# A change to a kernel

A Trainium2 kernel in Tile for eight cores. Each change is traced through the code before it is run; then its result is given, and at the end why.

## The inputs

From the reference program:

~~~python
kernel_name = 'mk_adj_preln_d4_adj_r2_d4028e'
~~~

The reference program's inputs, by name, type and shape, before any split over the cores:

~~~text
x: bfloat16 [3327, 256]
adj: bfloat16 [3327, 3327]
L0_gnn_W: bfloat16 [256, 256]
L0_gnn_a: bfloat16 [512, 1]
L0_gnn_wtrans: bfloat16 [512, 256]
L1_gnn_W: bfloat16 [256, 256]
L1_gnn_b: bfloat16 [256]
L2_gnn_weight: bfloat16 [256, 256]
L3_gnn_t: bfloat16 [1]
L3_gnn_weight: bfloat16 [256, 256]
~~~

## The kernel

This version passes the check below.

~~~python
from contextlib import ExitStack
from concourse import bass, mybir
from concourse.masks import make_identity
ALU = mybir.AluOpType
ACT = mybir.ActivationFunctionType
AX = mybir.AxisListType
BF = mybir.dt.bfloat16
F32 = mybir.dt.float32
I32 = mybir.dt.int32
N = 3327
D = 256
OWN = 416
NT = 4
SZ = [112, 112, 96, 96]
OFF = [0, 112, 224, 320]
KN = [7, 7, 6, 6]
K0 = [0, 7, 14, 20]
NK = 26
TAIL = 12
SH = 2
RING = 6
PW = 416 + SH
EPS = 1e-5
GROUPS = [list(range(8))]
def input_shard_spec():
    return {}
def kernel(tc, ins, outs):
    nc = tc.nc
    x, adj, out = ins["x"], ins["adj"], outs[0]
    with (
        tc.sbuf_pool(name="sb", bufs=1) as sb,
        tc.sbuf_pool(name="wk", bufs=2) as wk,
        tc.psum_pool(name="ps", bufs=1) as ps,
    ):
        def acc_tile(t, shape, dt, nm):
            return ps.tile(shape, dt, name=nm, tag=f"acc{t}")
        def z_tile(shape, dt, nm):
            return ps.tile(shape, dt, name=nm, tag="z", bufs=2)
        def m_tile(shape, dt, nm):
            return ps.tile(shape, dt, name=nm, tag="m", bufs=2)
        def load_rows(eng, pid, dst, src, f, t, between=None, body_=True, tail_=True):
            body = bass.AP(src, 0, [[NK * f, 128], [f, NK - 1], [1, f]])
            kn = KN[t] - (t == 3)
            rows = body[bass.ds(pid * 16, 16), K0[t]:K0[t] + kn, :].rearrange("p a f -> a p f")
            if body_:
                eng.dma_start(out=dst[0:16 * kn, t, 0:f], in_=rows)
            if t == 3 and tail_:
                tail = bass.AP(src, (NK - 1) * f, [[NK * f, 127], [1, f]])
                last = (pid * OWN + (OWN - 1)) % N
                eng.dma_start(out=dst[80:95, t, 0:f], in_=tail[bass.ds(pid * 16, 15), :])
                if between is not None:
                    between()
                eng.dma_start(out=dst[95:96, t, 0:f], in_=src[bass.ds(last, 1), :])
        front = ExitStack()
        front.enter_context(tc.manual_schedule())
        class Exchange:
            def __init__(self, dst, w):
                self.dst, self.w = dst, w
                self.es = ExitStack()
                self.cc = self.es.enter_context(tc.collective(replica_groups=GROUPS, shared_outs=[dst[:]], sems=NT))
                self.inc = [0] * NT
            def view(self, t):
                return self.dst[:, K0[t]:K0[t] + KN[t], 0:self.w]
            def send(self, t, src):
                self.inc[t] = self.cc.remote_dma_broadcast_einops(
                    self.view(t), src[:SZ[t], 0:self.w], remote_sem=self.cc.sems[t],
                    repeat="R (a p) f -> S (R p) a f", sizes={"p": 16})
            def wait(self, t):
                self.cc.wait_inc(self.cc.sems[t], self.inc[t], acquire=[self.view(t)])
            def close(self):
                self.es.close()
        W0 = sb.tile([128, 2, D], BF, name="W0")
        abc = sb.tile([128, 2, D], BF, name="abc")
        xin = sb.tile([128, NT, D], BF, name="xin")
        A = sb.tile([128, NT, 3328], BF, name="A")
        idf = sb.tile([128, 128], F32, name="idf")
        idb = sb.tile([128, 128], BF, name="idb")
        epst = sb.tile([128, 1], F32, name="epst")
        m1t = sb.tile([128, 1], F32, name="m1t")
        onesW = sb.tile([128, 34], BF, name="onesW")
        onesA, onesR = onesW[:, 2:34], onesW[:, 0:32]
        U2B = sb.tile([128, NK, 32], BF, name="U2B")
        c128 = sb.tile([128, 128], BF, name="c128")
        sel = sb.tile([128, 3], F32, name="sel")
        mv = sb.tile([128, NT, 2], F32, name="mv")
        wh1 = sb.tile([128, NT], F32, name="wh1")
        T = sb.tile([128, NK, OWN], BF, name="T")
        PM = sb.tile([128, 2 * NK + RING, PW], BF, name="PM")
        MP, MM = PM[:, 0:NK], PM[:, NK:2 * NK]
        PX = sb.tile([128, NK + RING, OWN], BF, name="PX")
        rxA = sb.tile([128, NK, D + 2], BF, name="rxA")
        rxB = sb.tile([128, NK, D], BF, name="rxB")
        hM = sb.tile([128, NK, D], BF, name="hM")
        warm = hM[:, 0:2, :].rearrange("p k f -> p (k f)")
        nc.vector.memset(warm, 0.0)
        nc.gpsimd.memset(A[:, 0, N:N + 1], 0.0)
        nc.vector.memset(A[64:128, 3, N:N + 1], 0.0)
        nc.scalar.dma_start(out=W0[:], in_=ins["L0_gnn_W"][:, :].rearrange("(b p) f -> p b f", p=128))
        nc.scalar.dma_start(out=abc[:], in_=ins["L0_gnn_a"][:, :].rearrange("(w f) o -> (o w) f", w=2).partition_broadcast(128))
        nc.scalar.preload_act_table_set("natural_log_exp_and_others")
        pid_s = nc.sync.partition_id()
        pid_a = nc.scalar.partition_id()
        pid_g = nc.gpsimd.partition_id()
        load_rows(nc.sync, pid_s, xin, x, D, 0)
        load_rows(nc.sync, pid_s, A, adj, N, 0)
        load_rows(nc.gpsimd, pid_g, xin, x, D, 1)
        make_identity(nc, idf[:])
        load_rows(nc.scalar, pid_a, xin, x, D, 2)
        load_rows(nc.scalar, pid_a, xin, x, D, 3)
        ex = Exchange(rxA, D + 2)
        def keep_warm(n, src, w):
            for _ in range(n):
                nc.tensor.matmul(w[:], lhsT=src[:, 0:128], rhs=src, start=True, stop=True)
        hot = acc_tile(3, [128, 416], F32, "warmup")
        keep_warm(7, warm[:, 0:416], hot)
        nc.vector.memset(c128[:], 1.0 / 128)
        nc.vector.memset(epst[:], EPS)
        nc.vector.memset(m1t[:], -1.0)
        nc.vector.memset(onesW[:], 0.0)
        nc.vector.memset(onesW[:, 2:3], 1.0)
        nc.vector.memset(mv[:], 1.0)
        nc.gpsimd.memset(wh1[:], 0.0)
        nc.gpsimd.memset(U2B[:], 0.0)
        nc.gpsimd.memset(MP[:, :, 0:1], 1.0)
        nc.gpsimd.memset(A[:, 1:3, N:N + 1], 0.0)
        for t in (1, 2):
            load_rows(nc.sync, pid_s, A, adj, N, t)
        load_rows(nc.sync, pid_s, A, adj, N, 3, body_=False)
        nc.gpsimd.memset(MP[:, :, 1:2], 0.0)
        nc.gpsimd.affine_select(out=MP[:, NK - 1, 0:1], in_=MP[:, NK - 1, 0:1], compare_op=ALU.is_ge, fill=0.0, base=126, pattern=[[0, 1]], channel_multiplier=-1)
        def cols(t):
            return slice(SH + OFF[t], SH + OFF[t] + SZ[t])
        trs = {}
        def transposes(t, tj, tag):
            s = SZ[t]
            At = A[:s, t, :].rearrange("i (P k) -> i k P", k=NK)
            alloc = {"z": z_tile, "m": m_tile}.get(tag) or (lambda *a: acc_tile(tag, *a))
            pt = alloc([128, KN[tj], s], BF, f"tr{t}_{tj}")
            for a in range(KN[tj]):
                nc.tensor.matmul(pt[:, a, :], lhsT=At[:, K0[tj] + a, :], rhs=idb[:s, :s], is_transpose=True, start=True, stop=True)
            trs[t, tj] = pt
        def evac(t, tj, act=False):
            dst = T[:, K0[tj]:K0[tj] + KN[tj], OFF[t]:OFF[t] + SZ[t]]
            if act:
                nc.scalar.copy(dst, trs[t, tj][:])
            else:
                nc.vector.tensor_copy(dst, trs[t, tj][:])
        def mask(t, tj, eng=None):
            ks = slice(K0[tj], K0[tj] + KN[tj])
            (eng or nc.vector).tensor_scalar(out=MP[:, ks, cols(t)], in0=T[:, ks, OFF[t]:OFF[t] + SZ[t]], scalar1=0.0, scalar2=None, op0=ALU.is_gt)
        def strip_sum(pd, c, first, final, ones, src):
            nc.tensor.matmul(pd[32 * c:32 * c + 32, :], lhsT=ones, rhs=src, start=first, stop=final, tile_position=(0, 32 * c), skip_group_check=True)
        def stat(t):
            st = wk.tile([128, 6], F32, name="st")
            nc.vector.bn_stats(out=st[:SZ[t]], in_=xin[:SZ[t], t, :])
            nc.vector.bn_aggr(out=mv[:SZ[t], t, :], in_=st[:SZ[t]])
        lnv = sb.tile([128, NT], F32, name="lnv")
        rstd = sb.tile([128, NT], F32, name="rstd")
        nmr = sb.tile([128, NT], F32, name="nmr")
        mine0 = sb.tile([128, NT, D + 2], BF, name="mine0")
        own2 = sb.tile([128, NT], F32, name="own2")
        wab = sb.tile([128, 2, D], F32, name="wab")
        def inv_std(p):
            nc.scalar.activation(out=lnv[:, p], in_=mv[:, p, 1], func=ACT.Ln, bias=epst[:])
            nc.scalar.activation(out=rstd[:, p], in_=lnv[:, p], func=ACT.Exp, scale=-0.5)
        def shift(p):
            nc.vector.scalar_tensor_tensor(out=nmr[:, p], in0=mv[:, p, 0], scalar=-1.0, in1=rstd[:, p], op0=ALU.mult, op1=ALU.mult)
        def h0(t):
            s = SZ[t]
            nc.scalar.activation(out=mine0[:s, t, 0:D], in_=xin[:s, t, :], func=ACT.Relu, scale=rstd[:s, t:t + 1], bias=nmr[:s, t:t + 1])
        def dot(t, w, out):
            s = SZ[t]
            junk = wk.tile([128, D], F32, name="junk")
            nc.vector.tensor_tensor_reduce(out=junk[:s], in0=mine0[:s, t, 0:D], in1=wab[:s, w, :], scale=1.0, scalar=0.0, op0=ALU.mult, op1=ALU.add, accum_out=out[:s, t:t + 1])
        def split(p, s):
            hi, lo = mine0[:s, p, D], mine0[:s, p, D + 1]
            nc.vector.tensor_copy(hi, own2[:s, p])
            nc.vector.tensor_tensor(out=lo, in0=own2[:s, p], in1=hi, op=ALU.subtract)
        LO, HI = slice(0, 2), slice(2, 4)
        nc.vector.tensor_copy(idb[:], idf[:])
        W0T = wk.tile([128, 2, D], BF, name="W0T", tag="junk")
        acb = wk.tile([128, 4, 128], BF, name="acb", tag="junk")
        pt0 = m_tile([128, 2, D], BF, "pt0")
        for ob in range(2):
            for ib in range(2):
                nc.tensor.matmul(pt0[:, ob, ib * 128:(ib + 1) * 128], lhsT=W0[:, ib, ob * 128:(ob + 1) * 128], rhs=idb[:], is_transpose=True, start=True, stop=True)
        pa = m_tile([128, 4, 128], F32, "pa")
        for w in range(2):
            for b in range(2):
                nc.tensor.matmul(pa[:, 2 * w + b, :], lhsT=abc[:, w, b * 128:(b + 1) * 128], rhs=c128[:], start=True, stop=True)
        keep_warm(3, warm[:, 0:416], hot)
        nc.vector.tensor_copy(W0T[:], pt0[:])
        nc.scalar.copy(acb[:], pa[:])
        pws = {}
        for w in (1, 0):
            pws[w] = m_tile([128, D], F32, "pw")
            for b in range(2):
                nc.tensor.matmul(pws[w][:], lhsT=acb[:, 2 * w + b, :], rhs=W0T[:, b, :], start=(b == 0), stop=(b == 1))
        pcw = z_tile([128, 2, 2], F32, "pcw")
        for ib in range(2):
            for w in range(2):
                for b in range(2):
                    nc.tensor.matmul(pcw[:, ib, w:w + 1], lhsT=W0T[:, b, ib * 128:(ib + 1) * 128], rhs=acb[:, 2 * w + b, 0:1], start=(b == 0), stop=(b == 1))
        wacb = sb.tile([128, 2, 2], BF, name="wacb")
        def norms():
            for w in range(2):
                for b in range(2):
                    wcol = wacb[:, b, w:w + 1]
                    nc.tensor.matmul(pn[:, w:w + 1], lhsT=wcol.to_broadcast([128, 128]), rhs=wcol, start=(w == 0 and b == 0), stop=(b == 1), skip_group_check=True)
        pn = z_tile([128, 2], F32, "pn")
        nrm = sb.tile([128, 2], F32, name="nrm")
        lim = sb.tile([128, 1], F32, name="lim")
        fast = sb.tile([128, 1], F32, name="fast")
        sc = sb.tile([128, 1], F32, name="sc")
        fl = sb.tile([1, 1], I32, name="fl")
        xr = sb.tile([128, NT, D], F32, name="xr")
        Wt = sb.tile([128, 4, D], BF, name="Wt")
        w1bc = sb.tile([128, OWN], F32, name="w1bc")
        rho = sb.tile([128, OWN], BF, name="rho")
        def own_scores(t):
            s = SZ[t]
            nc.tensor.matmul(pb[:, OFF[t]:OFF[t] + s], lhsT=wh1[:s, t:t + 1].to_broadcast([s, 128]), rhs=idf[:s, :s], start=True, stop=True)
        stat(0), stat(1)
        inv_std(LO)
        nc.scalar.copy(wab[:, 1, :], pws[1][:])
        shift(LO)
        nc.vector.tensor_copy(wacb[:], pcw[:])
        keep_warm(2, warm[:, 0:416], hot)
        norms()
        for tj in range(4):
            transposes(0, tj, tj)
        h0(0)
        nc.scalar.copy(wab[:, 0, :], pws[0][:])
        h0(1)
        stat(2)
        stat(3)
        dot(0, 1, own2)
        dot(1, 1, own2)
        inv_std(HI)
        shift(HI)
        split(slice(0, 1), 112)
        h0(2), h0(3)
        ex.send(0, mine0[:, 0])
        nc.gpsimd.memset(A[0:64, 3, N:N + 1], 0.0)
        load_rows(nc.sync, pid_s, A, adj, N, 3, tail_=False)
        evac(0, 0, True)
        transposes(1, 0, "z")
        evac(1, 0, True)
        transposes(1, 1, "z")
        dot(0, 0, wh1)
        dot(1, 0, wh1)
        pb = m_tile([128, OWN], F32, "pb")
        own_scores(0)
        own_scores(1)
        nc.vector.tensor_copy(nrm[:], pn[:])
        nc.vector.scalar_tensor_tensor(out=lim[:], in0=nrm[:, 0:1], scalar=0.64, in1=nrm[:, 1:2], op0=ALU.mult, op1=ALU.add)
        nc.vector.tensor_scalar(out=fast[:], in0=lim[:], scalar1=9.4, scalar2=None, op0=ALU.is_le)
        dot(2, 0, wh1)
        nc.vector.tensor_scalar(out=fl[:], in0=fast[0:1], scalar1=0.5, scalar2=None, op0=ALU.is_lt)
        nc.vector.tensor_scalar(out=sc[:], in0=fast[:], scalar1=-0.2, scalar2=None, op0=ALU.mult)
        dot(3, 0, wh1)
        own_scores(2)
        own_scores(3)
        dot(2, 1, own2)
        dot(3, 1, own2)
        split(slice(1, 2), 112)
        split(HI, 96)
        mask(0, 0, nc.gpsimd)
        ex.send(1, mine0[:, 1])
        ex.send(2, mine0[:, 2])
        ex.send(3, mine0[:, 3])
        nc.gpsimd.memset(Wt[:, 0, 0:2], 0.0)
        evac(0, 1, True)
        transposes(2, 0, 0)
        nc.scalar.activation(out=rho[:], in_=pb[:], func=ACT.Exp, scale=0.8)
        nc.scalar.copy(w1bc[:], pb[:])
        evac(0, 2, True)
        evac(0, 3, True)
        mask(1, 0)
        evac(2, 0)
        mask(2, 0)
        transposes(2, 1, "z")
        nc.vector.tensor_reduce(out=sel[:], in_=idf[:].rearrange("p (c m) -> p m c", m=32)[:, 0:3, :], axis=AX.X, op=ALU.add)
        mask(0, 1)
        for t in range(NT):
            ex.wait(t)
        ex.close()
        flag = nc.values_load(fl[0:1, 0:1], min_val=0, max_val=1)
        with tc.If(flag > 0):
            Ef = rxB[:].rearrange("p k f -> p (k f)").bitcast(F32)
            Xf = hM[:].rearrange("p k f -> p (k f)").bitcast(F32)
            X = Xf.rearrange("p (P k) -> p P k", k=NK)
            E3 = Ef.rearrange("p (k P) -> p k P", k=NK)
            wh2s = sb.tile([128, NK], F32, name="wh2s")
            ext = sb.tile([128, 2, NT], F32, name="ext")
            top = sb.tile([128, 2, NT], F32, name="top")
            nc.vector.tensor_tensor(out=wh2s[:], in0=rxA[:, :, D], in1=rxA[:, :, D + 1], op=ALU.add)
            nc.vector.tensor_tensor(out=E3, in0=idf[:].unsqueeze(1).to_broadcast([128, NK, 128]), in1=wh2s[:].unsqueeze(2).to_broadcast([128, NK, 128]), op=ALU.mult)
            for k in range(0, NK, 4):
                n = min(4, NK - k)
                pz = acc_tile(k // 4 % 2, [128, 4, 128], F32, "pz")
                nc.tensor.matmul(pz[:, 0:n, :].rearrange("p k P -> p (k P)"), lhsT=m1t[:].to_broadcast([128, 128]), rhs=Ef[:, 128 * k:128 * (k + n)], start=True, stop=True)
                nc.scalar.activation(out=X[:, :, k:k + n].rearrange("p P k -> p k P"), in_=pz[:, 0:n, :], func=ACT.Copy, scale=-1.0)
            nc.vector.memset(ext[:], 0.0)
            for t in range(NT):
                s = SZ[t]
                for w in range(2):
                    nc.vector.tensor_scalar(out=Ef[:s], in0=A[:s, t, :], scalar1=0.0, scalar2=1.0, op0=ALU.is_gt, op1=ALU.subtract)
                    nc.vector.scalar_tensor_tensor(out=Ef[:s], in0=Ef[:s], scalar=1e30, in1=Xf[:s], op0=ALU.mult, op1=(ALU.add, ALU.subtract)[w])
                    nc.vector.tensor_reduce(out=ext[:s, w, t:t + 1], in_=Ef[:s], axis=AX.X, op=ALU.max)
            for w in range(2):
                nc.vector.tensor_tensor(out=ext[:, w], in0=wh1[:], in1=ext[:, w], op=(ALU.add, ALU.subtract)[w])
                nc.vector.scalar_tensor_tensor(out=top[:, w], in0=ext[:, w], scalar=0.2, in1=ext[:, w], op0=ALU.mult, op1=ALU.max)
            pts = []
            for w in range(2):
                pt = acc_tile(2 + w, [128, OWN], F32, "pt")
                for t in range(NT):
                    s = SZ[t]
                    nc.tensor.matmul(pt[:, OFF[t]:OFF[t] + s], lhsT=top[:s, w, t:t + 1].to_broadcast([s, 128]), rhs=idf[:s, :s], start=True, stop=True)
                pts.append(pt)
            for k in range(0, NK, 8):
                n = min(8, NK - k)
                full = [128, n, OWN]
                Eg = Ef[:, 0:n * OWN].rearrange("p (k i) -> p k i", i=OWN)
                Xg = Xf[:, 0:n * OWN].rearrange("p (k i) -> p k i", i=OWN)
                nc.vector.tensor_tensor(out=Eg, in0=w1bc[:].unsqueeze(1).to_broadcast(full), in1=wh2s[:, k:k + n].unsqueeze(2).to_broadcast(full), op=ALU.add)
                nc.vector.scalar_tensor_tensor(out=Eg, in0=Eg, scalar=0.2, in1=Eg, op0=ALU.mult, op1=ALU.max)
                for w, dst in ((0, PX[:, k:k + n, :]), (1, MM[:, k:k + n, SH:])):
                    nc.vector.tensor_tensor(out=Xg, in0=Eg, in1=pts[w][:].unsqueeze(1).to_broadcast(full), op=ALU.subtract)
                    nc.vector.tensor_scalar(out=Xg, in0=Xg, scalar1=(1.0, -1.0)[w], scalar2=0.0, op0=ALU.mult, op1=ALU.min)
                    nc.scalar.activation(out=dst, in_=Xg, func=ACT.Exp)
        nc.sync.dma_start(out=Wt[:], in_=ins["L0_gnn_wtrans"][:, :].rearrange("(b p) f -> p b f", p=128))
        W1 = sb.tile([128, 2, D], BF, name="W1")
        nc.sync.dma_start(out=W1[:], in_=ins["L1_gnn_W"][:, :].rearrange("(b p) f -> p b f", p=128))
        W2r = sb.tile([128, 2, D], BF, name="W2r")
        nc.sync.dma_start(out=W2r[:], in_=ins["L2_gnn_weight"][:, :].rearrange("(b p) f -> p b f", p=128))
        W3 = sb.tile([128, 2, D], BF, name="W3")
        nc.sync.dma_start(out=W3[:], in_=ins["L3_gnn_weight"][:, :].rearrange("(b p) f -> p b f", p=128))
        b1 = sb.tile([128, D], BF, name="b1")
        nc.sync.dma_start(out=b1[:], in_=ins["L1_gnn_b"][:].unsqueeze(0).partition_broadcast(128))
        tsb = sb.tile([128, 1], BF, name="tsb")
        nc.sync.dma_start(out=tsb[:], in_=ins["L3_gnn_t"][:].unsqueeze(0).partition_broadcast(128))
        def spread(pd):
            ds = [wk.tile([128, 224], F32, name=f"ds{h}", bufs=1) for h in range(2)]
            nc.vector.tensor_copy(ds[0][:], pd[:, 0:224])
            nc.scalar.copy(ds[1][:, 0:192], pd[:, 224:OWN])
            return ds
        def to_columns(ds):
            pr = m_tile([128, NT, 3], F32, "pr")
            for t in range(NT):
                o = OFF[t] % 224
                nc.tensor.matmul(pr[:SZ[t], t, :], lhsT=ds[t // 2][:, o:o + SZ[t]], rhs=sel[:], start=True, stop=True)
            return pr
        def collect(pr, res):
            nc.vector.tensor_copy(res[:112, 0:2, :], pr[:112, 0:2, :])
            nc.vector.tensor_copy(res[:96, 2:4, :], pr[:96, 2:4, :])
        dsum = sb.tile([128, NT, 3], F32, name="dsum")
        dis = sb.tile([128, NT], F32, name="dis")
        lnd = sb.tile([128, NT], F32, name="lnd")
        neg = sb.tile([128, NT], F32, name="neg")
        rec = sb.tile([128, NT, 2], F32, name="rec")
        emp = sb.tile([128, NT], F32, name="emp")
        sg2 = sb.tile([128, 2, D], BF, name="sg2")
        W2 = sb.tile([128, 2, D], BF, name="W2")
        Wd = sb.tile([128, 2, D], BF, name="Wd")
        ts = sb.tile([128, 1], F32, name="ts")
        omt = sb.tile([128, 1], F32, name="omt")
        own1 = sb.tile([128, 16], F32, name="own1")
        cb = sb.tile([128, D], BF, name="cb")
        nc.gpsimd.memset(dsum[:], 1.0)
        accs = [acc_tile(t, [128, 4, SZ[t] + (SH if t == 0 else 0)], F32, f"y{t}") for t in range(NT)]
        Y0 = [SH, 0, 0, 0]
        def att(k, t):
            s = SZ[t]
            for sg, P, h in ((0, MP, rxA), (1, MM, hM)):
                lo = 0 if (t == 0 and sg == 0) else Y0[t]
                for b in range(2):
                    nc.tensor.matmul(accs[t][:, 2 * sg + b, lo:Y0[t] + s], lhsT=h[:, k, b * 128:(b + 1) * 128], rhs=P[:, k, SH + OFF[t] - Y0[t] + lo:SH + OFF[t] + s], start=(k == 0 and b == 0 and sg == 0), stop=(k == NK - 1), skip_group_check=True)
        wh2 = sb.tile([128, NK], F32, name="wh2")
        nw2 = sb.tile([128, NK], F32, name="nw2")
        v1 = sb.tile([128, NK], F32, name="v1")
        v2 = sb.tile([128, NK], F32, name="v2")
        u2 = sb.tile([128, NK], F32, name="u2")
        def factors(ks):
            nc.vector.tensor_tensor(out=wh2[:, ks], in0=rxA[:, ks, D], in1=rxA[:, ks, D + 1], op=ALU.add)
            nc.vector.tensor_scalar(out=nw2[:, ks], in0=wh2[:, ks], scalar1=-0.8, scalar2=None, op0=ALU.mult)
            nc.scalar.activation(out=u2[:, ks], in_=wh2[:, ks], func=ACT.Exp, scale=sc[:])
            nc.scalar.activation(out=v1[:, ks], in_=wh2[:, ks], func=ACT.Exp)
            nc.scalar.activation(out=v2[:, ks], in_=wh2[:, ks], func=ACT.Exp, scale=0.2)
        def sum_weights(ks):
            nc.gpsimd.tensor_copy(U2B[:, ks, 1], u2[:, ks])
        def scores(k0):
            for k in (k0, k0 + 1):
                nc.scalar.activation(out=PM[:, 2 * NK + k % RING, SH:], in_=w1bc[:], func=ACT.Exp, scale=-0.8, bias=nw2[:, k:k + 1])
        def scaled(k0):
            for k in (k0, k0 + 1):
                if k % 3 == 2 and k > 6:
                    nc.scalar.activation(out=hM[:, k, :], in_=rxA[:, k, 0:D], func=ACT.Copy, scale=u2[:, k:k + 1])
                else:
                    nc.gpsimd.tensor_scalar(out=hM[:, k, :], in0=rxA[:, k, 0:D], scalar1=u2[:, k:k + 1], scalar2=None, op0=ALU.mult)
        def positive(k):
            nc.vector.tensor_scalar(out=PX[:, NK + k % RING, :], in0=rho[:], scalar1=v1[:, k:k + 1], scalar2=v2[:, k:k + 1], op0=ALU.mult, op1=ALU.max)
        def row_sums(k0):
            for d in range(2):
                strip_sum(pdd, d, False, k0 == NK - 2, onesA, MP[:, k0 + d, SH:])
            for d in range(2):
                strip_sum(pdd, 2 + d, False, k0 == NK - 2, U2B[:, k0 + d, :], MM[:, k0 + d, SH:])
        def degrees(ks, lo=0, hi=OWN):
            for k in ks:
                strip_sum(pdd[:, lo:hi], k % 4, k < 4 and lo == 0, False, onesR, T[:, k, lo:hi])
        pdd = m_tile([128, OWN], F32, "pdd")
        keep_warm(10, T[:, 0, 0:D], pdd[:, 0:D])
        degrees(range(7), 0, OFF[3])
        transposes(3, 0, "m")
        late = {4: ((2, 1), (3, 1)), 10: ((3, 2),), 14: ((2, 3),), 16: ((3, 3),)}
        pool = {0: (1, 1), 6: (1, 2), 8: (2, 2), 12: (1, 3)}
        back = {0: ((1, 1), (2, 1)), 2: ((3, 1),), 4: ((1, 2),), 6: ((2, 2),), 8: ((3, 2),), 10: ((1, 3),), 12: ((2, 3),), 14: ((3, 3),)}
        forth = {0: ((1, 2),), 2: ((2, 2),), 4: ((3, 2),), 6: ((1, 3),), 8: ((2, 3),), 10: ((3, 3),)}
        sums = {2: (0, 2), 10: (4, 6, 8, 10), 16: (12, 14, 16), 22: (18, 20, 22)}
        def negative(k, n, lo=0, hi=OWN):
            slot = k % RING
            nc.vector.tensor_tensor(out=MM[:, k:k + n, SH + lo:SH + hi], in0=PM[:, bass.ds(flag * (k - NK - slot) + (2 * NK + slot), n), SH + lo:SH + hi], in1=MP[:, k:k + n, SH + lo:SH + hi], op=ALU.min)
        def masked(k, n, lo=0, hi=OWN):
            slot = k % RING
            nc.vector.tensor_tensor(out=MP[:, k:k + n, SH + lo:SH + hi], in0=PX[:, bass.ds(flag * (k - NK - slot) + (NK + slot), n), lo:hi], in1=MP[:, k:k + n, SH + lo:SH + hi], op=ALU.mult)
        factors(slice(0, 7))
        mask(0, 2)
        mask(0, 3)
        scores(0)
        positive(0), positive(1)
        scaled(0)
        sum_weights(slice(0, 7))
        evac(3, 0, True)
        for k0 in range(0, NK, 2):
            if k0 == 0:
                for k in (0, 1):
                    negative(k, 1, 0, OFF[3])
                    masked(k, 1, 0, OFF[3])
                    for t in range(3):
                        att(k, t)
                mask(3, 0)
                negative(0, 2, OFF[3])
                masked(0, 2, OFF[3])
            else:
                negative(k0, 2)
            if k0 == 2:
                masked(k0, 2)
            if k0 + 2 < NK:
                scores(k0 + 2)
                scaled(k0 + 2)
                positive(k0 + 2), positive(k0 + 3)
            if k0 > 2:
                masked(k0, 2)
            if k0 == 2:
                factors(slice(7, NK))
                sum_weights(slice(7, NK))
            for t, tj in late.get(k0, ()):
                mask(t, tj)
            for p in back.get(k0, ()):
                evac(*p, True)
            if k0 in pool:
                mask(*pool[k0], nc.gpsimd)
            if k0 == NK - 2:
                row_sums(k0)
                ds = spread(pdd)
                for t in range(2):
                    att(k0, t), att(k0 + 1, t)
                continue
            for k in (k0, k0 + 1):
                for t in (3,) if k0 == 0 else range(NT if k0 < NK - TAIL else 2):
                    att(k, t)
            if k0 == 0:
                degrees(range(7), OFF[3], OWN)
                transposes(3, 1, "m")
            for k in sums.get(k0, ()):
                row_sums(k)
            for p in forth.get(k0, ()):
                transposes(*p, "z")
            if k0 == 10:
                degrees(range(7, 19))
            if k0 == 16:
                degrees(range(19, NK))
            if k0 == 22:
                nc.scalar.mul(Wt[:, 2:4, :], Wt[:, 2:4, :], -1.0)
                nc.scalar.activation(out=sg2[:], in_=W2r[:], func=ACT.Sign)
        nc.gpsimd.tensor_tensor(out=Wd[:], in0=Wt[:, 0:2, :], in1=Wt[:, 2:4, :], op=ALU.add)
        def less1(t):
            nc.gpsimd.tensor_scalar(out=xr[:SZ[t], t, :], in0=xin[:SZ[t], t, :], scalar1=1.0, scalar2=None, op0=ALU.subtract)
        less1(0)
        less1(1)
        def stats(t):
            s = SZ[t]
            st = wk.tile([128, 6], F32, name="st")
            nc.vector.bn_stats(out=st[:s], in_=xr[:s, t, :])
            nc.vector.bn_aggr(out=mv[:s, t, :], in_=st[:s])
        def inv_norm(t, bias):
            s = SZ[t]
            lv = wk.tile([128, 2], F32, name="lv", bufs=4)
            nc.scalar.activation(out=lv[:s, 0:1], in_=mv[:s, t, 1:2], func=ACT.Ln, bias=epst[:s])
            kw = {} if bias is None else {"bias": bias}
            nc.scalar.activation(out=lv[:s, 1:2], in_=lv[:s, 0:1], func=ACT.Exp, scale=-0.5, **kw)
            return lv[:s, 1:2]
        def centre(t, eng):
            s = SZ[t]
            q = wk.tile([128, D], F32, name="q")
            eng.tensor_scalar(out=q[:s], in0=xr[:s, t, :], scalar1=mv[:s, t, 0:1], scalar2=0.0, op0=ALU.subtract, op1=ALU.max)
            return q
        def scale_to(t, q, r, dst):
            nc.vector.tensor_scalar(out=dst, in0=q[:SZ[t]], scalar1=r, scalar2=None, op0=ALU.mult)
        def outgoing(nm):
            return wk.tile([128, D], BF, name=nm, tag="mine", bufs=8)
        class Layer:
            def __init__(self, nm, rx, adjT=T, apart=False):
                self.adjT, self.apart = adjT, apart
                self.ac = []
                for t in range(NT):
                    a = acc_tile(t, [128, 2, 112], F32, f"{nm}{t}")
                    b = m_tile([128, 112], F32, f"{nm}{t}b") if apart and t == 3 else a[:, 1]
                    self.ac.append((a[:, 0], b, a))
                self.rx, self.seen, self.yt = rx, set(), {}
            def passes(self, tj, *tiles, halves=((0, 1),), part=slice(None)):
                for ti in tiles:
                    s = SZ[ti]
                    for bs in halves:
                        for k in range(K0[tj], K0[tj] + KN[tj])[part]:
                            for b in bs:
                                bank = ti, b if self.ac[ti][1].tensor is not self.ac[ti][0].tensor else 0
                                nc.tensor.matmul(self.ac[ti][b][:, :s], lhsT=self.rx[:, k, b * 128:(b + 1) * 128], rhs=self.adjT[:, k, OFF[ti]:OFF[ti] + s], start=(bank not in self.seen), stop=(k == NK - 1), skip_group_check=True)
                                self.seen.add(bank)
            def take(self, t):
                s = SZ[t]
                if self.apart and t == 3:
                    ya = wk.tile([128, 112], BF, name="ya")
                    yb = wk.tile([128, 112], BF, name="yb")
                    nc.scalar.copy(ya[:, :s], self.ac[t][0][:, :s])
                    nc.vector.tensor_copy(yb[:, :s], self.ac[t][1][:, :s])
                    self.yt[t] = ya, yb
                else:
                    yt = wk.tile([128, 4, 112], BF, name="yt")
                    nc.scalar.copy(yt[:, 0:2, :s], self.ac[t][2][:, :, :s])
                    self.yt[t] = yt[:, 0], yt[:, 1]
            def project(self, t, W):
                s = SZ[t]
                z = z_tile([128, D], F32, "z")
                for b in range(2):
                    nc.tensor.matmul(z[:s, :], lhsT=self.yt[t][b][:, :s], rhs=W[:, b, :], start=(b == 0), stop=(b == 1))
                return z
        zs, yts, us, ezs, lvs, dgs, sts, qs = {}, {}, {}, {}, {}, {}, {}, {}
        def tail0(t, ks):
            for k in ks:
                att(k, t)
        def take0(t):
            s, y0 = SZ[t], Y0[t]
            yt = wk.tile([128, 4, 112], BF, name="yt")
            if t == 0:
                nc.scalar.copy(yt[:, 2:4, :s], accs[t][:, 2:4, y0:y0 + s])
                nc.vector.tensor_copy(yt[:, 0:2, :s], accs[t][:, 0:2, y0:y0 + s])
            else:
                nc.scalar.copy(yt[:, :, :s], accs[t][:, :, y0:y0 + s])
            yts[t] = yt
        def project0(t):
            s, yt = SZ[t], yts[t]
            z = z_tile([128, 2, D], F32, "z0")
            for sg in (1, 0):
                for b in range(2):
                    nc.tensor.matmul(z[:s, sg, :], lhsT=yt[:, 2 * sg + b, :s], rhs=Wt[:, 2 * sg + b, :], start=(b == 0 and sg == 1), stop=(b == 1 and sg == 1), skip_group_check=True)
            zs[t] = z
        def add_mean(t):
            s = SZ[t]
            nc.tensor.matmul(zs[t][:s, 0, :], lhsT=dgs[t][:s, :s], rhs=cb[:s, :], start=False, stop=True, skip_group_check=True)
        def shift0(t):
            s = SZ[t]
            u = wk.tile([128, D], F32, name="u", tag="u")
            nc.scalar.activation(out=u[:s], in_=zs[t][:s, 0, :], func=ACT.Identity, scale=rec[:s, t, 0:1], bias=1.0)
            us[t] = u
        def weigh0(t):
            s = SZ[t]
            nc.vector.scalar_tensor_tensor(out=us[t][:s], in0=zs[t][:s, 1, :], scalar=rec[:s, t, 1:2], in1=us[t][:s], op0=ALU.mult, op1=ALU.add)
        def exp0(t):
            s = SZ[t]
            ez = wk.tile([128, D], F32, name="ez")
            nc.scalar.activation(out=ez[:s], in_=us[t][:s], func=ACT.Exp, bias=m1t[:s])
            ezs[t] = ez
        def elu0(t):
            s, u = SZ[t], us[t]
            nc.vector.scalar_tensor_tensor(out=u[:s], in0=ezs[t][:s], scalar=1.0, in1=u[:s], op0=ALU.min, op1=ALU.max)
        def add0(t):
            s, u = SZ[t], us[t]
            nc.vector.tensor_tensor(out=xr[:s, t, :], in0=u[:s], in1=xr[:s, t, :], op=ALU.add)
        def bn0(t):
            sts[t] = wk.tile([128, 6], F32, name="st")
            nc.vector.bn_stats(out=sts[t][:SZ[t]], in_=xr[:SZ[t], t, :])
        def aggr0(t):
            s = SZ[t]
            nc.vector.bn_aggr(out=mv[:s, t, :], in_=sts[t][:s])
        def inv0(t):
            s = SZ[t]
            lvs[t] = inv_norm(t, lnd[:s, t:t + 1])
        def centre0(t):
            qs[t] = centre(t, nc.vector)
        def final0(t):
            m = outgoing("mine1")
            if t == 1:
                nc.scalar.activation(out=m[:SZ[t], :], in_=qs[t][:SZ[t]], func=ACT.Copy, scale=lvs[t])
            else:
                scale_to(t, qs[t], lvs[t], m[:SZ[t], :])
            ex.send(t, m)
        ex = Exchange(rxB, D)
        hm = wk.tile([128, 2], BF, name="hm")
        nc.vector.tensor_scalar(out=hm[:], in0=accs[0][:, 0:2, 0], scalar1=1.0 / N, scalar2=None, op0=ALU.mult)
        tail = [range(k, k + 4) for k in range(NK - TAIL, NK, 4)]
        take0(0)
        prd = to_columns(ds)
        pc = m_tile([128, D], F32, "pc")
        for b in range(2):
            nc.tensor.matmul(pc[:], lhsT=hm[:, b:b + 1].to_broadcast([128, 128]), rhs=Wd[:, b, :], start=(b == 0), stop=(b == 1))
        nc.scalar.copy(cb[:], pc[:])
        project0(0)
        tail0(2, tail[0][:2])
        collect(prd, dsum)
        nc.vector.tensor_scalar(out=emp[:], in0=dsum[:, :, 0], scalar1=0.0, scalar2=None, op0=ALU.is_equal)
        nc.vector.scalar_tensor_tensor(out=rec[:], in0=dsum[:, :, 0:2], scalar=0.0, in1=dsum[:, :, 0:2], op0=ALU.is_equal, op1=ALU.add)
        for t in range(NT):
            s = SZ[t]
            dgs[t] = wk.tile([128, 112], BF, name="dg", bufs=4)
            (nc.gpsimd if t else nc.vector).tensor_scalar(out=dgs[t][:s, :s], in0=idb[:s, :s], scalar1=emp[:s, t:t + 1], scalar2=None, op0=ALU.mult)
        less1(2)
        less1(3)
        nc.gpsimd.tensor_copy(ts[:], tsb[:])
        nc.gpsimd.tensor_scalar(out=omt[:], in0=ts[:], scalar1=-1.0, scalar2=1.0, op0=ALU.mult, op1=ALU.add)
        nc.gpsimd.tensor_scalar(out=own1[:], in0=idf[:, bass.ds(pid_g * 16, 16)], scalar1=omt[:], scalar2=None, op0=ALU.mult)
        nc.vector.reciprocal(rec[:], rec[:])
        take0(1)
        add_mean(0)
        tail0(2, tail[0][2:])
        tail0(2, tail[1])
        project0(1)
        shift0(0)
        nc.vector.tensor_scalar(out=lnd[:], in0=dsum[:, :, 2], scalar1=1e-30, scalar2=None, op0=ALU.max)
        nc.vector.tensor_scalar(out=neg[:], in0=dsum[:, :, 2], scalar1=0.0, scalar2=-1e30, op0=ALU.is_le, op1=ALU.mult)
        weigh0(0)
        add_mean(1)
        tail0(2, tail[2])
        exp0(0)
        shift0(1)
        nc.scalar.activation(out=lnd[:], in_=lnd[:], func=ACT.Ln)
        elu0(0)
        add0(0)
        bn0(0)
        aggr0(0)
        weigh0(1)
        nc.vector.scalar_tensor_tensor(out=lnd[:], in0=lnd[:], scalar=-0.5, in1=neg[:], op0=ALU.mult, op1=ALU.add)
        take0(2)
        tail0(3, tail[0])
        tail0(3, tail[1])
        inv0(0)
        exp0(1)
        centre0(0)
        final0(0)
        elu0(1)
        add0(1)
        project0(2)
        add_mean(2)
        tail0(3, tail[2])
        shift0(2)
        weigh0(2)
        take0(3)
        exp0(2)
        bn0(1)
        aggr0(1)
        inv0(1)
        elu0(2)
        centre0(1)
        add0(2)
        pw2 = m_tile([128, 2, D], BF, "pw2")
        for ob in range(2):
            for db in range(2):
                nc.tensor.matmul(pw2[:, db, ob * 128:(ob + 1) * 128], lhsT=sg2[:, ob, db * 128:(db + 1) * 128], rhs=idb[:], is_transpose=True, start=True, stop=True)
        project0(3)
        add_mean(3)
        shift0(3)
        final0(1)
        bn0(2)
        aggr0(2)
        inv0(2)
        weigh0(3)
        centre0(2)
        exp0(3)
        ex.wait(0)
        a1 = Layer("a1", rxB)
        a1.passes(0, 0)
        final0(2)
        elu0(3)
        add0(3)
        bn0(3)
        aggr0(3)
        inv0(3)
        centre0(3)
        final0(3)
        nc.scalar.activation(out=dis[:], in_=lnd[:], func=ACT.Exp)
        nc.scalar.copy(W2[:], pw2[:])
        for t in range(1, NT):
            ex.wait(t)
        ex.close()
        ex1 = Exchange(rxA, D)
        def finish1(t):
            s = SZ[t]
            z = a1.project(t, W1)
            zz = wk.tile([128, D], F32, name="zz", tag="u")
            nc.vector.scalar_tensor_tensor(out=zz[:s], in0=z[:s], scalar=dis[:s, t:t + 1], in1=b1[:s], op0=ALU.mult, op1=ALU.add)
            total = wk.tile([128, 1], F32, name="total")
            nc.vector.scalar_tensor_tensor(out=xr[:s, t, :], in0=zz[:s], scalar=0.0, in1=xr[:s, t, :], op0=ALU.max, op1=ALU.add, accum_out=total[:s])
            m = outgoing("mine2")
            nc.vector.tensor_scalar(out=m[:s, :], in0=xr[:s, t, :], scalar1=float(D), scalar2=total[:s], op0=ALU.mult, op1=ALU.is_gt)
            ex1.send(t, m)
        a1.passes(0, 1, 2, 3)
        a1.passes(1, 0, 1, 2)
        a1.passes(2, 0, 1)
        a1.passes(1, 3, part=slice(0, 2))
        a1.passes(3, 0)
        a1.take(0)
        a1.passes(3, 1)
        finish1(0)
        a1.take(1)
        a1.passes(2, 2)
        finish1(1)
        a1.passes(1, 3, part=slice(2, 7))
        a1.passes(3, 2)
        a1.take(2)
        a1.passes(2, 3)
        finish1(2)
        a1.passes(3, 3)
        a1.take(3)
        ex1.wait(0)
        a2 = Layer("a2", rxA)
        a2.passes(0, 0)
        finish1(3)
        for t in range(1, NT):
            ex1.wait(t)
        ex1.close()
        ex2 = Exchange(rxB, D)
        TI = PX[:, 0:NK]
        for t in range(NT):
            ks = slice(K0[t], K0[t] + KN[t])
            nc.vector.tensor_scalar(out=TI[:, ks, :], in0=T[:, ks, :], scalar1=ts[:], scalar2=None, op0=ALU.mult)
        diag = bass.AP(PX.tensor, TI.offset, [list(TI.ap[0]), [OWN + 16, NK], [1, 16]])
        nc.vector.tensor_tensor(out=diag, in0=diag, in1=own1[:].unsqueeze(1).to_broadcast([128, NK, 16]), op=ALU.add)
        def finish2(t):
            s = SZ[t]
            z = a2.project(t, W2)
            nc.vector.scalar_tensor_tensor(out=xr[:s, t, :], in0=z[:s], scalar=0.0, in1=xr[:s, t, :], op0=ALU.max, op1=ALU.add)
            stats(t)
        def send2(t):
            m = outgoing("mine3")
            r = inv_norm(t, None)
            scale_to(t, centre(t, nc.vector), r, m[:SZ[t], :])
            ex2.send(t, m)
        a2.passes(0, 1)
        a2.passes(1, 0, 1)
        a2.passes(2, 0, 1)
        a2.passes(0, 2)
        a2.passes(3, 0)
        a2.take(0)
        a2.passes(3, 1)
        finish2(0)
        a2.take(1)
        send2(0)
        a2.passes(1, 2)
        finish2(1)
        a2.passes(2, 2)
        a2.passes(3, 2)
        a2.take(2)
        send2(1)
        a2.passes(0, 3)
        finish2(2)
        a2.passes(1, 3)
        a2.passes(2, 3)
        a2.passes(3, 3)
        a2.take(3)
        send2(2)
        ex2.wait(0)
        a3 = Layer("a3", rxB, TI, True)
        a3.passes(0, 0)
        finish2(3)
        send2(3)
        for t in range(1, NT):
            ex2.wait(t)
        ex2.close()
        ex3 = Exchange(rxA, D)
        def finish3(t):
            s = SZ[t]
            z = a3.project(t, W3)
            m = outgoing("mine4")
            nc.vector.tensor_tensor(out=m[:s, :], in0=z[:s], in1=xr[:s, t, :], op=ALU.add)
            ex3.send(t, m)
        a3.passes(1, 0)
        a3.passes(0, 1)
        a3.passes(1, 1)
        a3.passes(2, 0, 1)
        a3.passes(3, 0)
        a3.take(0)
        a3.passes(3, 1)
        finish3(0)
        a3.take(1)
        a3.passes(0, 2)
        finish3(1)
        for tj in range(1, 4):
            a3.passes(tj, 2)
        a3.take(2)
        a3.passes(0, 3)
        finish3(2)
        for b in range(2):
            for tj in range(1, 4):
                a3.passes(tj, 3, halves=((b,),))
        a3.take(3)
        finish3(3)
        for t in range(NT):
            ex3.wait(t)
        ex3.close()
        body = bass.AP(out, 0, [[NK * D, 128], [D, NK - 1], [1, D]])
        for t in range(NT):
            kn = KN[t] - (t == 3)
            (nc.gpsimd if t == 2 else nc.sync).dma_start(out=body[:, K0[t]:K0[t] + kn, :], in_=rxA[:, K0[t]:K0[t] + kn, 0:D])
        tail = bass.AP(out, (NK - 1) * D, [[NK * D, 127], [1, D]])
        nc.sync.dma_start(out=tail, in_=rxA[:127, NK - 1, 0:D])
        front.close()
~~~

## The check

Each version is built for the chip and then run in the instruction-level simulator with its race detector on. The run must end, and the outputs must be finite and agree with the reference within bounds. A version can fail by a data race, a semaphore race, a deadlock, NaN or inf, wrong values, a read of memory that it has not written, or a refusal by the build. The simulator fills memory that was never written with NaN and refuses most reads of bytes that still belong to an earlier tile. Tile gives a tile its slot at its first write; tiles of one tag take their slots in the order in which the code first writes them, while other ready work may be reordered; a deadlock over slots is found when the kernel is built.

## Change 1, to the kernel above

~~~diff
--- before.py
+++ after.py
@@ -271,17 +271,11 @@
         ex.send(3, mine0[:, 3])
         nc.gpsimd.memset(Wt[:, 0, 0:2], 0.0)
         evac(0, 1, True)
-        transposes(2, 0, 0)
+        transposes(2, 0, "z")
         nc.scalar.activation(out=rho[:], in_=pb[:], func=ACT.Exp, scale=0.8)
         nc.scalar.copy(w1bc[:], pb[:])
         evac(0, 2, True)
-        evac(0, 3, True)
         mask(1, 0)
-        evac(2, 0)
-        mask(2, 0)
-        transposes(2, 1, "z")
-        nc.vector.tensor_reduce(out=sel[:], in_=idf[:].rearrange("p (c m) -> p m c", m=32)[:, 0:3, :], axis=AX.X, op=ALU.add)
-        mask(0, 1)
         for t in range(NT):
             ex.wait(t)
         ex.close()
@@ -313,7 +307,7 @@
                 nc.vector.scalar_tensor_tensor(out=top[:, w], in0=ext[:, w], scalar=0.2, in1=ext[:, w], op0=ALU.mult, op1=ALU.max)
             pts = []
             for w in range(2):
-                pt = acc_tile(2 + w, [128, OWN], F32, "pt")
+                pt = acc_tile(1 + w, [128, OWN], F32, "pt")
                 for t in range(NT):
                     s = SZ[t]
                     nc.tensor.matmul(pt[:, OFF[t]:OFF[t] + s], lhsT=top[:s, w, t:t + 1].to_broadcast([s, 128]), rhs=idf[:s, :s], start=True, stop=True)
@@ -409,10 +403,14 @@
             for k in ks:
                 strip_sum(pdd[:, lo:hi], k % 4, k < 4 and lo == 0, False, onesR, T[:, k, lo:hi])
         pdd = m_tile([128, OWN], F32, "pdd")
-        keep_warm(10, T[:, 0, 0:D], pdd[:, 0:D])
+        factors(slice(0, 7))
+        evac(2, 0)
+        mask(2, 0)
+        keep_warm(6, rxA[:, 0, 0:D], pdd[:, 0:D])
+        transposes(2, 1, "z")
         degrees(range(7), 0, OFF[3])
         transposes(3, 0, "m")
-        late = {4: ((2, 1), (3, 1)), 10: ((3, 2),), 14: ((2, 3),), 16: ((3, 3),)}
+        late = {0: ((0, 1),), 4: ((2, 1), (3, 1)), 10: ((3, 2),), 12: ((0, 2),), 14: ((2, 3),), 16: ((3, 3),), 18: ((0, 3),)}
         pool = {0: (1, 1), 6: (1, 2), 8: (2, 2), 12: (1, 3)}
         back = {0: ((1, 1), (2, 1)), 2: ((3, 1),), 4: ((1, 2),), 6: ((2, 2),), 8: ((3, 2),), 10: ((1, 3),), 12: ((2, 3),), 14: ((3, 3),)}
         forth = {0: ((1, 2),), 2: ((2, 2),), 4: ((3, 2),), 6: ((1, 3),), 8: ((2, 3),), 10: ((3, 3),)}
@@ -423,13 +421,12 @@
         def masked(k, n, lo=0, hi=OWN):
             slot = k % RING
             nc.vector.tensor_tensor(out=MP[:, k:k + n, SH + lo:SH + hi], in0=PX[:, bass.ds(flag * (k - NK - slot) + (NK + slot), n), lo:hi], in1=MP[:, k:k + n, SH + lo:SH + hi], op=ALU.mult)
-        factors(slice(0, 7))
-        mask(0, 2)
-        mask(0, 3)
         scores(0)
         positive(0), positive(1)
         scaled(0)
+        nc.vector.tensor_reduce(out=sel[:], in_=idf[:].rearrange("p (c m) -> p m c", m=32)[:, 0:3, :], axis=AX.X, op=ALU.add)
         sum_weights(slice(0, 7))
+        evac(0, 3, True)
         evac(3, 0, True)
         for k0 in range(0, NK, 2):
             if k0 == 0:
~~~

### Trace

1. Hunks in order.
 - (a) `transposes(2, 0, ...)` moves from PSUM tag acc0 to tag z (bufs=2). Before the exchange waits, `evac(0, 3)`, `evac(2, 0)`, `mask(2, 0)`, `transposes(2, 1, "z")`, the `sel` reduce and `mask(0, 1)` go.
 - (b) In the `tc.If`, `pt` moves from acc2/acc3 to acc1/acc2.
 - (c) After `pdd`, `factors`, `evac(2, 0)`, `mask(2, 0)`, a 6-fold `keep_warm` on rxA and `transposes(2, 1, "z")` appear. `late` gains (0,1) at 0, (0,2) at 12 and (0,3) at 18.
 - (d) The old `factors`, `mask(0, 2)` and `mask(0, 3)` go; `sel` and `evac(0, 3, True)` come before `evac(3, 0, True)`.

2. Slots of tag z. First writes: pcw, pn, tr1_0, tr1_1, tr2_0, tr2_1. tr1_0 takes pcw's slot, and tr1_1 takes pn's after the `nrm` copy. tr2_0 needs tr1_0 released: `evac(1, 0, True)` comes earlier on ScalarE. tr2_0 is [128, 7, 96] bf16, 1344 bytes, inside one 2 KiB bank.

3. tr2_1 is the delicate one: tr1_1 is still live (`back[0]` reads it inside the loop). Would strict rotation give tr2_1 the slot of tr1_1? Then PE would stop at `transposes(2, 1)`, ScalarE would stop at `evac(3, 0, True)` waiting for PE's later `transposes(3, 0, "m")`, and `evac(1, 1)` would stand behind it: a deadlock.
 Test with tag m: pt0, pa, pw, pw, pb, pdd, tr3_0, tr3_1. Rotation would put tr3_1 on pdd's slot at k0=0, though pdd is written until k0=24 and read by `spread(pdd)`; PE would hang in the passing version too. So a slot is taken from those free. For tr2_1 that is tr2_0's slot, released by `evac(2, 0)` on VectorE, written before it and dependent only on tr2_0. No cycle.

4. Tag acc3 now holds tr0_3 across the If. Does anything want acc3 before `evac(0, 3, True)`? `pt` used acc3, and now uses acc1 and acc2. tr0_1 and tr0_2 are evacuated before the If. pz alternates acc0 and acc1 over 7 trips; the last acc1 pz (k=20) is read by its activation before `pt` w=0 takes acc1. acc0's tr0_0 was read by `evac(0, 0, True)`.
 The next acc3 claimant is y3, first written by `att(k, 3)` at k0=0. `evac(0, 3, True)` precedes the loop on ScalarE and needs only the early PE transposes. Closed.

5. `keep_warm(6, rxA[:, 0, 0:D], pdd[:, 0:D])`: lhsT is [128, 128] and rhs [128, 256], both bf16, with 256 fp32 output columns in one bank. rxA column block 0 arrives under `ex.wait(0)` with acquire of its view, before this. Do the warm results pollute pdd? `degrees(range(7), 0, OFF[3])` starts strips k=0..3 with start true, which clears each quadrant's bits over the bank, as the Trainium skill's PSUM page states; so columns are overwritten, and columns 320 to 415 later find clear bits too. Closed.

6. T before `degrees`: k=0..6, columns 0..319, from `evac(0, 0)`, `evac(1, 0)` and the moved `evac(2, 0)`, all written earlier. `negative(0, 1, 0, 320)` needs masks (0,0), (1,0), (2,0): the last now follows `evac(2, 0)` at once.

7. Deferred masks. (0,1) fills MP k=7..13 in trip 0; the first reader is `negative(6, 2)`, k=6,7. (0,2) fills k=14..19 in trip 12, after `negative(12, 2)` and `masked(12, 2)` touch 12 and 13; the first reader is trip 14. (0,3) fills k=20..25 in trip 18; the first reader is trip 20. None overwrites an already masked weight, and `row_sums` for those k comes later. The pool mask (1,1) on GpSimd writes other columns than (0,1). Their T sources are evacuated before; (0,3) by the moved copy.

8. T with tj=3 is read by `degrees(range(19, NK))` in trip 16: `back` finishes (3,3) at 14, and (0,3) precedes the loop. Closed.

9. `factors(slice(0, 7))` reads rxA after the waits and `sc` from before the If; its u2, v1, v2 and nw2 precede `scores`, `positive`, `scaled` and `sum_weights`. `sel` is written before the loop, and its first reader is `to_columns(ds)` after it. On ScalarE, the factors' exps wait only for VectorE's `wh2`; VectorE's `evac(2, 0)` waits only for an early transpose.

10. Weighing. No fault follows. The riskiest access is tr2_1's slot while tr1_1 lives, closed by the moved `evac(2, 0)` and by tr3_1's example; next is tr0_3 across the If, closed by `acc_tile(1 + w, ...)`. A pass is expected, the residual doubt being slot handling across the If.

Verdict before the run: it passes the check (chance of passing: 90 in 100).

### Result

The version passed the check.

## Why change 1 passed

A near version deadlocked:

~~~text
concourse.bass_interp.DeadlockException: Deadlock detected!
Tile pt_436 (needed by I-375, BassTileConditionalBlock from kernel.py::283) is waiting for a slot of tag 'acc3' of pool 'ps' (bufs=1); all of that tag's slots are held by tr0_3_265.
If the tiles on a line above must be live at the same time, raise bufs= for their tag or give some of them another tag.
Core 0, ins I-473, InstDMACopy from kernel.py::326 deadlocked waiting for instruction I-375, BassTileConditionalBlock from kernel.py::283 to start in instruction I-473
Core 0, ins I-475, InstDMACopy from kernel.py::328 deadlocked waiting for instruction I-473, InstDMACopy from kernel.py::326 to start in instruction I-475
[cut]
~~~

From that version to this one:

~~~diff
--- before.py
+++ after.py
@@ -308,5 +308,5 @@
             pts = []
             for w in range(2):
-                pt = acc_tile(2 + w, [128, OWN], F32, "pt")
+                pt = acc_tile(1 + w, [128, OWN], F32, "pt")
                 for t in range(NT):
                     s = SZ[t]
~~~

The easiest break is PSUM tag acc3, which has one slot. The change drops `evac(0, 3, True)` from before the exchange waits and puts it back after `sum_weights(slice(0, 7))`, so tr0_3 stays live across `tc.If(flag > 0)`. In the near version, `acc_tile(2 + w, [128, OWN], F32, "pt")` wants acc3 for w=1 inside that block. The message says it: pt_436, needed by the BassTileConditionalBlock I-375, waits for acc3, held by tr0_3_265. Tile treats the block as one unit, so I-375 cannot start, and the copy that would free tr0_3 is written after it. That the arm might not be taken at run time does not matter.

The rule comes from the message (one slot, still held) and the code (release after the block). `acc_tile(1 + w, ...)` asks for acc1 and acc2 instead. `evac(0, 1, True)` and `evac(0, 2, True)` stay before the block and free them; the last acc1 pz, at k=20, has its read written before pt. Before the change the old `evac(0, 3, True)`, placed before the block, protected `2 + w`. Once the block is over, acc3 is freed by the moved copy ahead of y3's first write.

This deadlock is Tile's own, so no program of the near version reaches a chip. The passing version on a chip: not run.

The trace in hindsight. The forecast was right. Step 4 decided it: it asked whether anything wants acc3 before the moved copy, and answered that "`pt` used acc3, and now uses acc1 and acc2". Recounted: `range(0, 26, 4)` gives 7 trips, k=20 gives 5 % 2 = 1, so acc1 holds. 

Step 10 ranked tr2_1's slot first and acc3 second; the near run broke at acc3. Step 3 inferred that a slot is taken from those free, using tr3_1 beside pdd, since the allocator is not printed. The pass agrees with that, and settles the doubt of step 10 about slots across the If for this build. A run with flag above 0 is not shown.

To carry over. When a PSUM evacuation is moved past a conditional block, list every tile written inside the block and check that none takes the tag still held, when that tag has one slot, as acc3 here, whether or not the arm is expected to run.
